# A change to a kernel

A Trainium2 kernel in raw Bass. Each change is traced through the code before it is run; then its result is given, and at the end why.

## The inputs

From the reference program:

~~~python
kernel_name = 'mk_gnn_preln_d4_gnn_r8_78c9fd'
~~~

The reference program's inputs, by name, type and shape:

~~~text
x: float32 [6250, 64]
src: int32 [206250]
dst: int32 [206250]
edge_type_16: int32 [206250]
edge_type_32: int32 [206250]
edge_weight: float32 [206250]
L1_gnn_beta: float32 [2]
L2_gnn_weight: float32 [16, 64, 64]
L3_gnn_basis: float32 [30, 64, 64]
L3_gnn_coeff: float32 [32, 30]
L3_gnn_self_weight: float32 [64, 64]
L3_gnn_bias: float32 [64]
~~~

## The kernel

This version passes the check below. Parts that the changes do not touch are left out, as marked.

~~~python
import concourse.bass as bass
from concourse import mybir
from contextlib import ExitStack
F32 = mybir.dt.float32
BF16 = mybir.dt.bfloat16
I32 = mybir.dt.int32
ALU = mybir.AluOpType
ACT = mybir.ActivationFunctionType
AX = mybir.AxisListType.X
P = 128
ITEMS = 6
RING = 6
LONG = 12
THREE = 3
CREDIT = 16
D = 64
ROW = D + 1
FIELDS = 6
BIG = float(2 ** 100)
# ... lines 20 to 25 stand in the diff
class Plan:
    def __init__(self, nodes, edges, rel_a, rel_b, bases):
        self.nodes, self.edges = nodes, edges
        self.rel_a, self.rel_b, self.bases = rel_a, rel_b, bases
        self.blocks = -(-nodes // P)
        self.last = nodes - (self.blocks - 1) * P
        self.lanes, self.cols = P, -(-edges // P)
        self.full, self.left = edges // self.cols, edges % self.cols
# ... lines 34 to 43 left out
        self.groups = -(-most // ITEMS)
        self.items = self.groups * ITEMS
        assert self.last < P, "a row behind the last node serves the padding"
        self.loops = (self.groups - RING) // RING - 1
        self.loops -= 2 + self.loops % 2
        first = RING * (self.loops + 1)
        for r in range(self.loops):
            assert self.whole_by(r) <= RING * (r + 1)
        self.rest, at = {}, 0
        for r in range(self.loops, self.blocks - 2):
            at = max(self.whole_by(r) - first, at)
# ... lines 55 to 57 left out
        assert at <= self.groups - first
        self.ends_last = range(self.blocks - 2, self.blocks)
    def whole_by(self, r):
        return self.groups if r >= self.blocks - 2 else -(-(-(-(r + 1) * self.items // (self.blocks - 1))) // ITEMS)
# ... lines 62 to 64 left out
class At:
    def __init__(self, g):
        self.g = g
        self.turn, self.part = g // LONG, g % LONG // RING
        self.rnd, self.slot = g // RING, g % RING
        self.two, self.three = g % 2, g % 3
class Piece:
    def __init__(self, rnd, slot):
        self.g, self.slot, self.two = rnd * TURNS + slot, slot, slot % 2
def gnn_program(nc, x, src, dst, type_a, type_b, weight, beta, w_a, basis, coeff, w_self, bias, out):
    pl = Plan(x.shape[0], src.shape[0], w_a.shape[0], coeff.shape[0], basis.shape[0])
    NB, LANES, COLS, NI, NG = pl.blocks, pl.lanes, pl.cols, pl.items, pl.groups
    CH = pl.stage
    FULL = NB - 1
    def scratch(name, shape, dt=F32):
        return nc.dram_tensor(name, shape, dt).ap()
    bins_dst = scratch("bins_dst", (P * NI, FIELDS), I32)
    tables = [scratch(f"table{k}", (NB * P, D if k == 0 else ROW)) for k in range(3)]
    table_a = scratch("table_a", (NB * P * pl.rel_a, D))
    table_b = scratch("table_b", (NB * P * pl.rel_b, D))
    rel_w = scratch("rel_w", (pl.rel_b, D, D))
# ... lines 86 to 91 stand in the diff
            return ctx.enter_context(nc.sbuf_tensor(name, shape, dt))
        def sem(name):
            return ctx.enter_context(nc.semaphore(name))
        WCOLS = (pl.rel_a + pl.rel_b + 1) * D
        ZW = max(8 * COLS, 2 * NB * D + NB * ROW + (RING + 2) * ITEMS * ROW,
                 2 * NB * D + WCOLS)
        Z = sb("Z", [P, ZW])
        PAIR = ITEMS * ROW
        SPAN = (NB + ITEMS - 1) * ROW
        pay_d = sb("pay_d", [P, max(COLS * (FIELDS + 1), 2 * SPAN + CHUNK, NB * ROW + 8 * 512)], I32)
        PC = pl.piece
        weights = sb("weights", [P, max(3 * WCOLS // 2, COLS)])
        pd = sb("pd", [P, max(NI * FIELDS, 2 * D * D)], I32)
        def zcol(k, dt=F32):
            return Z[0:LANES, k * COLS:(k + 1) * COLS].bitcast(dt) if dt != F32 else Z[0:LANES, k * COLS:(k + 1) * COLS]
        src_c, dst_c, typ_c = zcol(0, I32), zcol(1, I32), zcol(2, I32)
        wgt_c, pos_c, tmp_c, earlier = zcol(3), zcol(5), zcol(6), zcol(7)[0:NB, :]
        bin_c, hot_c = zcol(4, BF16)[:, 0:COLS], zcol(4, BF16)[:, COLS:2 * COLS]
        tmp_i, lane_i = zcol(6, I32), zcol(5, I32)
# ... lines 111 to 113 left out
        typ_b = weights[0:LANES, 0:COLS].bitcast(I32)
# ... lines 115 to 119 left out
        assert o + 2 * PC * NB <= NI * FIELDS
        exp_3 = Z[:, COLS:COLS + 3 * COLS // 2].bitcast(BF16).rearrange("p (k c) -> p k c", k=3)
        low_c, high_c = hot_c, bin_c
        item_tmp = Z[:, 6 * COLS:6 * COLS + NI]
        slot_d = sb("slot_d", [P, 2, CH, FIELDS + 1], I32)
        PADS = max(c for c in range(1, 300) if NI % c == 0)
        pads = sb("pads", [P, PADS * FIELDS], I32)
        padi = pads[:, :].rearrange("p (n f) -> p n f", f=FIELDS)
        padf = pads[:, :].bitcast(F32).rearrange("p (n f) -> p n f", f=FIELDS)
        pdi = pd[:, 0:NI * FIELDS].rearrange("p (n f) -> p n f", f=FIELDS)
        pdf = pd[:, 0:NI * FIELDS].bitcast(F32).rearrange("p (n f) -> p n f", f=FIELDS)
# ... lines 131 to 142 left out
        rows = Z[:, o:o + RING * ITEMS * ROW].rearrange("p (s j f) -> p s j f", s=RING, j=ITEMS)
# ... lines 144 to 173 left out
        before = sb("before", [P, P])
# ... lines 175 to 194 left out
        cand = sb("cand", [P, P])
        node_max = sb("node_max", [P, P])
# ... lines 197 to 266 left out
        p_pair = ps[:, 3:6, 0:ITEMS * ROW]
# ... lines 268 to 282 left out
        RUNS = [min(THREE, CH - c) for c in range(0, CH, THREE)]
        RUN_COLS, LAST_RUN = [sum(RUNS[k::2]) for k in range(2)], (len(RUNS) - 1) % 2
# ... lines 285 to 295 left out
        table_made, table_stored = sem("table_made"), sem("table_stored")
# ... lines 297 to 300 left out
        blk_steps = [sem(f"blk_step{k}") for k in range(1, 16)]
        blk_root = sem("blk_root")
        blk_turned, ht_kept = sem("blk_turned"), sem("ht_kept")
        self_made, part_made, part_kept = sem("self_made"), sem("part_made"), sem("part_kept")
        half_stored = [sem(f"half_stored{h}") for h in range(4)]
        half_gathered = [sem(f"half_gathered{s}") for s in range(RING)]
# ... lines 307 to 312 stand in the diff
        dst_rows, multiplied, dotted, scored, scored_b = sem("dst_rows"), sem("multiplied"), sem("dotted"), sem("scored"), sem("scored_b")
        spread, group_max, max_made, top_made, risen = sem("spread"), sem("group_max"), sem("max_made"), sem("top_made"), sem("risen")
        keep_made, edge_max, shift_made, exp_made = sem("keep_made"), sem("edge_max"), sem("shift_made"), sem("exp_made")
        msg_made, summed = sem("msg_made"), sem("summed")
        tile_cleared, mass_made = sem("tile_cleared"), sem("mass_made")
        lift_made, low_made = sem("lift_made"), sem("low_made")
        added = sem("added")
        def done(n):
            return n + 1 + CREDIT
        EDGE, AGNN, PLAIN = "edge", "agnn", "plain"
        class Pass:
            def __init__(self, kind, every, gather, column=0, table=None):
                self.p = every
                self.kind, self.column, self.table = kind, column, table
                self.every = every * NG
                self.gather = gather * NG
                self.nth = gather
                self.softmax, self.scaled = kind == AGNN, kind != PLAIN
# ... lines 331 to 336 stand in the diff
        def packed(at, j):
            two = at.known[j // 2]
            return (two - (two >> 12) * 4096, two >> 12)[j % 2]
        def first_place(at):
            return packed(at, 0).with_bounds(min_val=0, max_val=(NB - 1) * ROW)
        def offset_of(at, j):
            return packed(at, j).with_bounds(min_val=0, max_val=j * ROW) if j else 0
        def read_places(eng, at, words):
            at.known = nc.values_load_multi_w_load_instructions(
                packs[0:1, bass.ds(at.g * (ITEMS // 2), words)], engines=[eng.engine], min_val=0, max_val=2 ** 24 - 1,
                skip_runtime_bounds_check_because="places of blocks, packed")[1]
        def run_pass(eng, steps, count=NG, blocks=None):
            low, high = min(o for o, _ in steps), max(o for o, _ in steps)
            first = -low + RING
            assert first + RING * pl.loops + high <= count
            def turn(i):
                for off, step in steps:
                    if 0 <= i + off < count:
                        step(At(i + off))
            for i in range(-high, first):
                turn(i)
            for t in range(pl.loops):
                for k in range(RING):
                    turn(first + t * RING + k)
                    for step in blocks.get(k, ()):
                        step(Rank(t, t * RING + (RING - 1)))
            for j, i in enumerate(range(first + RING * pl.loops, count - low)):
                turn(i)
                for r, k in pl.rest.get(j, ()):
                    for step in blocks.get(k, ()):
                        step(Rank(r, pl.whole_by(r) - 1, r - pl.loops + 1))
            for r in pl.ends_last:
                for k in range(RING):
                    for step in blocks.get(k, ()):
                        step(Rank(r, NG - 1, r - pl.loops + 1))
        def run_pieces(eng, step):
            with eng.Fori(0, COLS // PC // TURNS) as t:
                for k in range(TURNS):
                    step(Piece(t, k))
# ... lines 376 to 378 left out
        WIDTH = {2: 256, 3: 512}
        PARTS = {2: pl.rel_a * D // WIDTH[2], 3: pl.rel_b * D // WIDTH[3]}
        HALVES = {2: pl.rel_a * D // 512, 3: pl.rel_b * D // 512}
# ... lines 382 to 396 left out
        def table_stores(k):
            return 16 * (1 + k * NB)
# ... lines 399 to 407 left out
        def _(sp):
# ... lines 409 to 422 left out
            sp.dma_start(bins_dst.rearrange("(p k n) f -> p k (n f)", p=P, n=PADS),
                         pads[:, :].unsqueeze(1).to_broadcast([P, NI // PADS, PADS * FIELDS])).then_inc(pads_stored, 16)
            sp.dma_start(basis_sb, basis.rearrange("b i o -> b (i o)")).then_inc(loaded_basis, 16)
            sp.dma_start(coeff_t[:, :], coeff.rearrange("r b -> b r"), allow_slow_non_contiguous=True).then_inc(loaded_basis, 16)
            sp.dma_start(bias_sb[:, :], bias.unsqueeze(0).to_broadcast([P, D])).then_inc(loaded_small, 16)
            sp.dma_start(beta_sb[:, :], beta.unsqueeze(0).to_broadcast([P, 2])).then_inc(loaded_small, 16)
            def stage(n, s):
                sp.dma_start(slot_d[0:LANES, s, :, :], payd[:, bass.ds((n * 2 + s) * CH, CH), :]).then_inc(staged[s], 16)
            for part, end in enumerate(pl.ends):
                sp.wait_ge(pay_ready, part + 1)
                first = pl.ends[part - 1] if part else 1
# ... lines 434 to 436 left out
                with sp.Fori(0, end - first) as t:
                    for s in range(2):
                        sp.wait_ge(scattered[s][LAST_RUN], (t + first) * (16 * RUN_COLS[LAST_RUN]))
                        stage(t + first, s)
# ... lines 441 to 446 left out
            sp.dma_start(pd[:, 0:NI * FIELDS], bins_dst.rearrange("(p n) f -> p (n f)", p=P)).then_inc(bins_loaded_d, 16)
            sp.wait_ge(local_kept, LOCAL_TURNS)
            sp.dma_start(locals_[0:FULL_TURNS * P * P].rearrange("(c n l) -> n c l", n=P, l=P), local_t[:, 0:FULL_TURNS, :]).then_inc(local_stored, 16)
            if NI % P:
                sp.dma_start(locals_[FULL_TURNS * P * P:NI * P].rearrange("(n l) -> n l", l=P),
                             local_t[0:NI % P, FULL_TURNS, :]).then_inc(local_stored, 16)
            sp.wait_ge(local_stored, LOCAL_STORES)
            def node_of(r):
                return nc.values_load_multi_w_load_instructions(
                    node_of_rank[0:1, r:r + 1], engines=[sp.engine], min_val=0, max_val=(NB - 1) * P,
                    skip_runtime_bounds_check_because="nodes of blocks")[1][0]
            sp.wait_ge(table_made, 1)
            for r in range(FULL):
                known = node_of(r).with_bounds(min_val=0, max_val=(NB - 2) * P)
                sp.dma_start(x_sb[:, r, :], x[bass.ds(known, P), :]).then_inc(x_reloaded, 16)
            sp.dma_start(x_sb[0:pl.last, FULL, :], x[FULL * P:, :]).then_inc(x_reloaded, 16)
# ... lines 463 to 468 stand in the diff
                    sp.dma_start(local_row[:, s, :], locals_[s * CHUNK:(s + 1) * CHUNK].unsqueeze(0).to_broadcast([P, CHUNK])).then_inc(local_loaded[s], 16)
            def store_rows(p, r):
                rank = Rank(r, 0, max(r - pl.loops + 1, 0))
# ... lines 472 to 505 stand in the diff
                if r < FULL:
# ... lines 507 to 512 stand in the diff
            nc.gpsimd.iota(iota[:, :], pattern=[[1, WIDE]], base=0, channel_multiplier=0,
                           allow_small_or_imprecise_dtypes=True).then_inc(iota_made, 1)
            nc.gpsimd.iota(lane[:, :], pattern=[[0, 1]], base=0, channel_multiplier=1,
                           allow_small_or_imprecise_dtypes=True).then_inc(iota_made, 1)
            g = nc.gpsimd
            g.memset(padi[:, :, 0], pl.nodes)
# ... lines 519 to 523 left out
            def scatter(n, s):
                pool.wait_ge(staged[s], (n + 1) * 16)
                for c in range(CH):
                    run, last = c // THREE, c % THREE == THREE - 1 or c == CH - 1
                    if last and run:
                        pool.wait_ge(scattered[s][(run - 1) % 2], (n * RUN_COLS[(run - 1) % 2] + sum(RUNS[(run - 1) % 2:run:2])) * 16)
                    elif last and n + s:
                        pool.wait_ge(scattered[1 - s][LAST_RUN], (n + s) * RUN_COLS[LAST_RUN] * 16)
                    nc.gpsimd.indirect_dma_start(
                        bins_dst, bass.IndirectOffsetOnAxis(ap=slot_d[0:LANES, s, c, FIELDS:FIELDS + 1], axis=0),
# ... lines 534 to 541 left out
            def gather(ps_):
                used = msg_made if ps_.scaled else summed
                width = ROW if ps_.softmax else D
                for g in range(NG):
                    at, ago = At(g), At(g - 1) if g else None
                    pool.wait_ge(used, done(g + (ps_.gather if ps_.scaled else ps_.every) - RING))
                    for j in range(ITEMS):
# ... lines 549 to 555 stand in the diff
                                (half_gathered if j < THREE else gathered)[at.slot], 16)
            pool.wait_ge(bins_loaded_d, 16)
            for k, ps_ in enumerate([p_edge] + p_agnn):
                pool.wait_ge(table_stored, table_stores(k))
                gather(ps_)
            for k, ps_ in enumerate(p_plain):
                for h in range(HALVES[k + 2]):
                    pool.wait_ge(half_stored[h], 16 * NB * (k + 1 if h < HALVES[2] else 1) + 1)
                gather(ps_)
        @block.scalar
        def _(act):
            for s in (hot_t_made, hot_32_made, pen_made, fallen, keep_made, exp_made, mass_made):
                act.sem_inc(s, CREDIT + NG)
# ... lines 569 to 582 left out
            def work(ps_):
                e = ps_.every
                def penalty(at):
                    act.wait_ge(local_loaded[at.part], 16 * ((ps_.p - 1) * LOADS[at.part] + at.turn + 1))
                    nc.scalar.activation(pen_t[:, at.slot, :], local_row[:, at.part, at.slot * ITEMS * P:(at.slot + 1) * ITEMS * P],
                                         ACT.Abs, bias=less_lane[:, 0:1], scale=BIG).then_inc(pen_made, 1)
                def narrow_hots(at):
                    act.wait_ge(pen_made, done(e + at.g))
                    nc.scalar.activation(hot_t[:, at.slot, :, :].rearrange("p j e -> p (j e)"), pen_t[:, at.slot, :], ACT.Relu,
                                         bias=ones[:, 0:1], scale=-1.0 / BIG).then_inc(hot_t_made, 1)
                def wide_hots(at):
                    act.wait_ge(dst_rows, done(e + at.g - 2))
                    nc.scalar.activation(hot_32[:, at.two, :, :].rearrange("p j e -> p (j e)"), pen_t[:, at.slot, :], ACT.Relu,
                                         bias=ones[:, 0:1], scale=-1.0 / BIG).then_inc(hot_32_made, 1)
                def exponentials(at):
                    act.wait_ge(shift_made, done(e + at.g))
                    nc.scalar.activation(p_exp[:, at.two, :], shifted[:, at.two, :], ACT.Exp).then_inc(exp_made, 1)
                    nc.scalar.activation(msg[:, at.two, :, D], shifted[:, at.two, :], ACT.Exp).then_inc(mass_made, 1)
                def falls(at):
                    act.wait_ge(risen, done(e + at.g))
                    nc.scalar.activation(fall[:, at.two, :], rise[:, at.three, :], ACT.Relu, scale=-1.0).then_inc(fallen, 1)
                def factors(at):
                    act.wait_ge(fallen, done(e + at.g))
                    nc.scalar.activation(keep[:, at.slot, :], fall[:, at.two, :], ACT.Exp, scale=-1.0).then_inc(keep_made, 1)
                def tile_clear(at):
                    if at.g > 1:
                        act.wait_ge(added, done(e + at.g - 2))
                        nc.scalar.copy(p_items[at.two].rearrange("p (j f) -> p j f", j=ITEMS),
                                       zeros[:, 0:ROW].unsqueeze(1).to_broadcast([P, ITEMS, ROW])).then_inc(tile_cleared, 1)
# ... lines 612 to 646 left out
                def part_copied(c):
                    def one(at):
                        act.wait_ge(part_made, part_of(p, at, c + 1))
                        half = c * WIDTH[p] // 512
                        if spare_of(at) == 0 and c * WIDTH[p] % 512 == 0:
                            act.wait_ge(half_stored[half], (at.n + (p == 3 and half < HALVES[2]) * NB) * 16 + 1)
# ... lines 653 to 692 left out
            act.dma_start(tables[0].rearrange("(b p) f -> p b f", p=P), tab_0).then_inc(table_stored, 16)
# ... lines 694 to 698 left out
        def _(dve):
            for s in (factor_kept, hot_f_made, msg_made, added):
                dve.sem_inc(s, CREDIT)
            for s in (multiplied, dotted, scored, group_max, max_made, top_made, risen, shift_made, scored_b, lift_made, low_made):
                dve.sem_inc(s, CREDIT + NG)
# ... lines 704 to 750 left out
            def hot_col(turn, b, cut):
                dve.wait_ge(hot_col_used, turn - TURNED + CREDIT + 1)
                v.tensor_scalar(hot_cols[turn % TURNED][:, cut], bin_c[:, cut], float(b), None, ALU.is_equal).then_inc(hot_col_made, 1)
# ... lines 754 to 776 left out
            is_wide = nc.values_load_multi_w_load_instructions(
                wide[0:1, 0:1], engines=[dve.engine], min_val=0, max_val=1,
                skip_runtime_bounds_check_because="the result of a comparison")[1][0]
            with dve.If(is_wide == 1):
                dve.wait_ge(hot_col_used, WIDE_AT + CREDIT)
                dve.wait_ge(loaded_src, EACH)
                for k, (keys, less) in enumerate(((src_c, out_w), (dst_c, in_w))):
# ... lines 784 to 787 left out
                    with dve.Fori(0, NB) as b:
                        turn = k * NB + b
                        with dve.Fori(0, P) as n:
# ... lines 791 to 797 left out
                            v.reduce_max(cand[:, bass.ds(n, 1)], tmp_c, AX).then_inc(reduced, 1)
                            dve.wait_ge(reduced, i + 1)
                        v.engine_nop().then_inc(cand_made, 1)
                        dve.wait_ge(cand_turned, turn + 1)
                        v.reduce_max(block_max[:, :], p_max[:, 0:P], AX).then_inc(block_max_made, 1)
                        dve.wait_ge(block_max_made, turn + 1)
                        dve.wait_ge(node_max_spread, turn + 1)
                        v.tensor_copy(node_max[:, :], p_max[:, 0:P]).then_inc(node_max_kept, 1)
                        dve.wait_ge(node_max_kept, turn + 1)
# ... lines 807 to 837 left out
            for part, (start, end) in enumerate(zip([0] + pl.ends, pl.ends)):
# ... lines 839 to 849 left out
                def take_ranks(b):
                    turn = part * NB + b
                    dve.wait_ge(hot_col_used, NB + turn + CREDIT + 1)
                    if turn:
                        dve.wait_ge(ranks_taken, turn)
                    v.tensor_tensor(pos_c[:, cut], pos_c[:, cut], p_rank[:, turn % 2, 0:n], ALU.max).then_inc(ranks_taken, 1)
# ... lines 856 to 908 left out
            def piece(at):
# ... lines 910 to 916 left out
                v.tensor_tensor(parted[:, at.slot, 0:PC * 3 * NB].rearrange("p (c k b) -> p c k b", c=PC, k=3),
# ... lines 918 to 940 left out
            def work(ps_):
                e = ps_.every
                link(v.tensor_copy(numbers_2 if ps_.softmax else numbers_7, iota[:, 0:P]))
                def items(a, at):
                    return a[:, bass.ds(at.g * ITEMS, ITEMS)]
                def one_hots(at):
                    nodes = items(ps_.local, at).unsqueeze(2).to_broadcast([P, ITEMS, P])
                    every = (numbers_2 if ps_.softmax else numbers_7).unsqueeze(1).to_broadcast([P, ITEMS, P])
                    if ps_.softmax:
                        dve.wait_ge(summed, done(e + at.g - 3))
                        v.tensor_tensor(hot_f[:, at.three, :, :], every, nodes, ALU.is_equal).then_inc(hot_f_made, 1)
                    else:
                        dve.wait_ge(summed, done(e + at.g - 3))
                        v.tensor_tensor(hot_d[:, at.three, :, :], every, nodes, ALU.is_equal).then_inc(hot_f_made, 1)
                    if ps_.kind == EDGE:
# ... lines 956 to 962 stand in the diff
                                    ALU.mult).then_inc(multiplied, 1)
                def dot_products(at):
                    dve.wait_ge(multiplied, done(e + at.g))
                    v.reduce_sum(dot[:, at.two, :], prod[:, at.two, :, :], AX).then_inc(dotted, 1)
                def scores(at):
                    dve.wait_ge(dotted, done(e + at.g))
                    v.tensor_tensor(score[:, at.three, :], dot[:, at.two, :], rows[:, at.slot, :, D], ALU.mult).then_inc(scored, 1)
                def lifts(at):
                    dve.wait_ge(scored, done(e + at.g))
                    v.tensor_scalar(lifted[:, at.two, :], score[:, at.three, :], lift[:, ps_.nth - 1:ps_.nth], None,
                                    ALU.add).then_inc(lift_made, 1)
                def hot_scores(at):
                    dve.wait_ge(lift_made, done(e + at.g))
                    v.tensor_tensor(hot_score[:, at.two, :, :], hot_f[:, at.three, :, :],
                                    lifted[:, at.two, :].unsqueeze(2).to_broadcast([P, ITEMS, P]), ALU.mult).then_inc(scored_b, 1)
                def group_maxima(at):
                    dve.wait_ge(spread, done(e + at.g))
                    v.reduce_max(gmax[:, at.two, :].rearrange("p (a j) -> p a j", a=2),
                                 p_v[:, :, 0:HALF * P].rearrange("p a (j e) -> p a j e", j=HALF), AX).then_inc(group_max, 1)
                def lowers(at):
                    dve.wait_ge(group_max, done(e + at.g))
                    v.tensor_scalar(lowered[:, at.two, :], gmax[:, at.two, :], lift[:, ps_.nth - 1:ps_.nth], None,
                                    ALU.subtract).then_inc(low_made, 1)
                def run_at(at, k):
                    k = (at.slot * ITEMS + k) % (RING * ITEMS)
                    return run[:, k:k + 1]
                def new_maxima(at):
                    o = at.slot * ITEMS
                    dve.wait_ge(low_made, done(e + at.g))
                    v.tensor_tensor_scan(run[:, o:o + ITEMS], items(fresh_b[:, 0, :], at), lowered[:, at.two, :], run_at(at, -1),
                                         ALU.add, ALU.max).then_inc(max_made, 1)
                def tops(at):
                    o = at.slot * ITEMS
                    back = slice(o + ITEMS - 2, o - 1 if o else None, -1)
                    dve.wait_ge(max_made, done(e + at.g))
                    v.tensor_tensor_scan(run[:, back], items(fresh_b[:, 1, :], at)[:, 0:ITEMS - 1], run[:, back], run_at(at, ITEMS - 1),
                                         ALU.add, ALU.max).then_inc(top_made, 1)
                def rises(at):
                    dve.wait_ge(top_made, done(e + at.g))
                    v.tensor_tensor(rise[:, at.three, :], run_at(at, -1), run_at(at, 0), ALU.subtract).then_inc(risen, 1)
                def less_maxima(at):
                    dve.wait_ge(edge_max, done(e + at.g))
                    v.tensor_tensor(shifted[:, at.two, :], score[:, at.three, :], p_tops[1 - at.two], ALU.subtract).then_inc(shift_made, 1)
                def messages(at):
                    if ps_.softmax:
                        dve.wait_ge(exp_made, done(e + at.g))
                        to, factor = msg[:, at.two, :, :], p_exp[:, at.two, :]
# ... lines 1010 to 1016 stand in the diff
                                    factor.unsqueeze(2).to_broadcast([P, ITEMS, D]), ALU.mult).then_inc(msg_made, 1)
                def sums_added(at):
                    dve.wait_ge(added, done(e + at.g - 1))
                    read_places(dve, at, 1)
                    dve.wait_ge(summed, done(e + at.g))
                    of_blocks = acc[:, bass.ds(first_place(at), PAIR)]
                    v.scalar_tensor_tensor(out=of_blocks, in0=of_blocks, scalar=keep[:, at.slot, :],
# ... lines 1024 to 1026 left out
                def x_of(rank):
                    return x_flat[:, bass.ds(rank.n * D, D)]
                def whole(rank):
                    rank.place = rank.n * ROW
                    dve.wait_ge(added, done(e + rank.last))
                    return acc[:, bass.ds(rank.place, D)], acc[:, bass.ds(rank.place + D, 1)]
                def cleared(rank, k):
                    of_block = acc[:, bass.ds(rank.place, ROW)]
# ... lines 1035 to 1042 left out
                def row_free(rank):
                    dve.wait_ge(table_stored, (rank.n * 16 if not rank.spare else 0) + table_stores(p))
                def with_factor(rank, k, column):
                    if ps_.softmax:
# ... lines 1047 to 1051 left out
                    then(rank, k + 1, v.tensor_scalar(tabs[:, rank.spare, D:ROW], blk_c[:, 3:4], beta_sb[:, column:column + 1], None, ALU.mult))
                def unit_row(rank, k):
                    to = unit[:, bass.ds(rank.place, D)]
# ... lines 1055 to 1134 left out
                def direct_sums(at):
                    dve.wait_ge(added, done(e + at.g - 1))
                    read_places(dve, at, 1)
                    dve.wait_ge(summed, done(e + at.g))
# ... lines 1139 to 1143 left out
                elif ps_.kind == EDGE:
                    dve.wait_ge(table_made, 1)
                    dve.wait_ge(table_stored, 16)
# ... lines 1147 to 1187 left out
            for h in range(HALVES[2]):
                dve.wait_ge(half_stored[h], 16 * NB + 1)
            v.memset(rows[:, :, :, D], 1.0).then_inc(ones_set, 1)
# ... lines 1191 to 1193 left out
        def _(pe):
            pe.sem_inc(summed, CREDIT)
            for s in (dst_rows, spread, edge_max):
                pe.sem_inc(s, CREDIT + NG)
# ... lines 1198 to 1218 left out
            is_wide = nc.values_load_multi_w_load_instructions(
                wide[0:1, 0:1], engines=[pe.engine], min_val=0, max_val=1,
                skip_runtime_bounds_check_because="the result of a comparison")[1][0]
            counts(GUARD_AT + 1, WIDE_AT)
            with pe.If(is_wide == 1):
                with pe.Fori(0, 2 * NB) as b:
                    pe.wait_ge(cand_made, b + 1)
                    mm(p_max[:, 0:P], cand[:, :], ident[:, :], start=True, stop=True).then_inc(cand_turned, 1)
# ... lines 1227 to 1235 left out
            for part, (start, end) in enumerate(zip([0] + pl.ends, pl.ends)):
                pe.wait_ge(from_made, part + 1)
                begin, n = start * 2 * CH, (end - start) * 2 * CH
                for b in range(NB):
                    turn = part * NB + b
                    hot = hot_cols[(NB + turn) % TURNED]
                    pe.wait_ge(hot_col_made, NB + turn + 1)
                    if turn > 1:
                        pe.wait_ge(ranks_taken, turn - 1)
# ... lines 1245 to 1276 left out
            def work(ps_):
                e = ps_.every
                def rows_of_destinations(at):
                    read_places(pe, at, ITEMS // 2)
                    pe.wait_ge(hot_32_made, done(e + at.g))
                    if at.g > 2:
                        pe.wait_ge(shift_made, done(e + at.g - 3))
                    for j in range(ITEMS):
                        place = (first_place(at) + offset_of(at, j)).with_bounds(min_val=0, max_val=(NB - 1) * ROW)
                        of_block = unit[:, bass.ds(place, D)]
                        last = mm(p_row[:, at.two, j, :], hot_32[:, at.two, j, :], of_block, start=True, stop=True)
                    last.then_inc(dst_rows, 1)
                def spread_scores(at):
                    pe.wait_ge(scored_b, done(e + at.g))
# ... lines 1291 to 1294 left out
                def maxima_of_edges(at):
                    pe.wait_ge(top_made, done(e + at.g))
                    for j in range(ITEMS):
                        k = at.slot * ITEMS + j
                        last = mm(p_tops[1 - at.two][:, j:j + 1], hot_t[:, at.slot, j, :], run[:, k:k + 1], start=True, stop=True)
# ... lines 1300 to 1302 left out
                def sums_per_item(at):
                    to = p_items[at.two]
                    read_places(pe, at, ITEMS // 2)
                    if at.g < 2:
                        pe.wait_ge(added, done(e + at.g - 2))
                        opened(to)
                        pe.wait_ge(mass_made, done(e + at.g))
                    else:
                        pe.wait_ge(tile_cleared, (p - 1) * (NG - 2) + at.g - 1)
                    pe.wait_ge(msg_made, done(ps_.gather + at.g))
                    for j in range(ITEMS):
                        last = mm(to[:, bass.ds(offset_of(at, j), ROW)], hot_f[:, at.three, j, :], msg[:, at.two, j, :],
                                  start=False, stop=at.g > 1 or j == ITEMS - 1, skip_group_check=at.g > 1)
                    last.then_inc(summed, 1)
                def sums_per_node(at):
                    if not ps_.scaled:
                        pe.wait_ge(hot_f_made, done(e + at.g))
                    read_places(pe, at, ITEMS // 2)
                    pe.wait_ge(added, done(e + at.g - 3))
                    opened(p_pair[:, at.three, :])
                    if ps_.scaled:
# ... lines 1324 to 1330 stand in the diff
                                  start=False, stop=j == ITEMS - 1)
                    last.then_inc(summed, 1)
                p = ps_.p
                def turn_block(rank):
                    turned = OPS[p] - (p == 3)
                    pe.wait_ge(blk_step(turned), step_of(p, rank, turned))
                    if p == 2:
# ... lines 1338 to 1351 left out
                def part_product(c):
                    n = len(p_part[p])
                    ago = n if c >= n else c + PARTS[p] - max(q for q in range(PARTS[p]) if q % n == c)
                    def one(rank):
                        pe.wait_ge(ht_kept, block_of(p, rank) + 1)
                        pe.wait_ge(part_kept, part_of(p, rank, c + 1 - ago))
# ... lines 1358 to 1364 left out
                if ps_.softmax:
# ... lines 1366 to 1408 left out
~~~

## The check

Each version is built for the chip and then run in the instruction-level simulator with its race detector on. The run must end, and the outputs must be finite and agree with the reference within bounds. A version can fail by a data race, a semaphore race, a deadlock, NaN or inf, wrong values, a read of memory that it has not written, or a refusal by the build. The simulator fills memory that was never written with NaN and refuses most reads of bytes that still belong to an earlier tile. The race detector takes semaphore waits and drains, with what follows from them, as order. Queue order serves between TensorE's matmuls and transposes, except in the row-tile case below; on another engine it does not order a compute instruction's write after an earlier compute instruction's read, whatever the distance. It also counts as data races, when nothing orders them, two engines on one PSUM bank and 32-partition quadrant, reads included; two matmuls from different row tiles of one tiling mode into one bank and quadrant; and two Pool instructions in which different Q7 cores both read or both write the same 16 partitions, the cores being counted from each operand's start partition. A wait on an engine's compute instruction covers its earlier compute instructions. Most reads of SBUF or PSUM bytes last written under another tensor's name are refused, padding included.

## Change 1, to the kernel above

~~~diff
--- before.py
+++ after.py
@@ -20,6 +20,7 @@
 MARK = float(2 ** 20)
 LN_EPS = 1e-5
 TURNS = 4
+BATCH = 8
 NORM_EPS = 1e-12
 TINY = 2e-38
 RANGE = 40.0
@@ -86,6 +87,9 @@
     CHUNK = RING * ITEMS * P
     FULL_TURNS = NI // P
     locals_ = scratch("locals_", ((FULL_TURNS + 1) * P * P,), BF16)
+    FIRST = (25, 25, 30, 28, 21)
+    TAKEN = [range(first, NG - 20, 2 * RING) for first in FIRST]
+    fetched = scratch("fetched", (sum(len(t) for t in TAKEN), P, ROW))
     ctx = ExitStack()
     with ctx:
         def sb(name, shape, dt=F32):
@@ -307,6 +311,9 @@
         gathered = [sem(f"gathered{s}") for s in range(RING)]
         local_turned, local_kept, local_stored = sem("local_turned"), sem("local_kept"), sem("local_stored")
         local_loaded = [sem("local_loaded0"), sem("local_loaded1")]
+        indices_loaded = sem("indices_loaded")
+        row_fetched = [sem(f"row_fetched{k}") for k in range(10)]
+        ring_filled = sem("ring_filled")
         hot_t_made, hot_32_made, pen_made, fallen = sem("hot_t_made"), sem("hot_32_made"), sem("pen_made"), sem("fallen")
         hot_f_made = sem("hot_f_made")
         factor_kept = sem("factor_kept")
@@ -331,6 +338,12 @@
                 self.local = pdf[:, :, 1]
             def gathers(self, at):
                 return self.nth * -(-(NG - at.slot) // RING) + at.rnd
+        def taken_before(ps_, at):
+            return sum(1 for q in range(ps_.p + 1) for g in TAKEN[q] if g % RING == at.slot and (q < ps_.p or g <= at.g))
+        def landed(ps_, at):
+            return (ps_.gathers(at) + 1) * (16 * THREE) - 16 * taken_before(ps_, at)
+        def ring_fills(ps_, at):
+            return 16 * (sum(len(TAKEN[q]) for q in range(ps_.p)) + TAKEN[ps_.p].index(at.g) + 1)
         p_edge = Pass(EDGE, 0, 0, 0, tables[0])
         p_agnn = [Pass(AGNN, 1, 1, 0, tables[1]), Pass(AGNN, 2, 2, 0, tables[2])]
         p_plain = [Pass(PLAIN, 3, 3, 4, table_a), Pass(PLAIN, 4, 4, 5, table_b)]
@@ -463,6 +476,44 @@
             def chunk(every, c, s, size):
                 sp.wait_ge(pen_made, done(every + (c - 1) * RING - 1))
                 sp.dma_start(local_row[:, s, 0:size], locals_[bass.ds(c * CHUNK, size)].unsqueeze(0).to_broadcast([P, size])).then_inc(local_loaded[s], 16)
+            index_of = [cand, node_max]
+            def indices(ps_):
+                groups = TAKEN[ps_.p]
+                step = 2 * RING * ITEMS
+                first = groups[0] * ITEMS + ITEMS - 1
+                of_items = bins_dst.rearrange("(l i) f -> i l f", l=P)[first:first + (len(groups) - 1) * step + 1:step, :, ps_.column]
+                sp.dma_start(index_of[ps_.p % 2][0:len(groups), :].bitcast(I32), of_items,
+                             allow_slow_non_contiguous=True).then_inc(indices_loaded, 16)
+            def half_fetched(ps_, turn):
+                t, half = turn // 2, turn % 2
+                if t >= len(TAKEN[ps_.p]):
+                    return
+                if turn == 0:
+                    sp.wait_ge(indices_loaded, 16 * (ps_.p + 1))
+                    if ps_.scaled:
+                        sp.wait_ge(table_stored, table_stores(ps_.p))
+                    else:
+                        for h in range(HALVES[ps_.p - 1]):
+                            sp.wait_ge(half_stored[h], 16 * NB * (ps_.p - 2 if h < HALVES[2] else 1) + 1)
+                n = sum(len(TAKEN[q]) for q in range(ps_.p)) + t
+                width = ROW if ps_.softmax else D
+                for first in range(half * P // 2, (half + 1) * P // 2, BATCH):
+                    known = nc.values_load_multi_w_load_instructions(
+                        index_of[ps_.p % 2][t:t + 1, first:first + BATCH].bitcast(I32), engines=[sp.engine], min_val=0,
+                        max_val=ps_.table.shape[0] - 1, skip_runtime_bounds_check_because="rows of edges or the row of the padding")[1]
+                    for k in range(BATCH):
+                        sp.dma_start(fetched[n, first + k:first + k + 1, 0:width],
+                                     ps_.table[bass.ds(known[k], 1), :]).then_inc(row_fetched[n % 10], 16)
+            def into_ring(ps_, turn):
+                t = turn // 2 - 1
+                if turn % 2 or not 0 <= t < len(TAKEN[ps_.p]):
+                    return
+                at = At(TAKEN[ps_.p][t])
+                n = sum(len(TAKEN[q]) for q in range(ps_.p)) + t
+                width = ROW if ps_.softmax else D
+                sp.wait_ge(row_fetched[n % 10], (n // 10 + 1) * P * 16)
+                sp.wait_ge(msg_made if ps_.scaled else summed, done(at.g + (ps_.gather if ps_.scaled else ps_.every) - RING))
+                sp.dma_start(rows[:, at.slot, ITEMS - 1, 0:width], fetched[n, :, 0:width]).then_inc(ring_filled, 16)
             def first_chunks(every):
                 sp.wait_ge(pen_made, done(every - 1))
                 for s in range(2):
@@ -472,34 +523,53 @@
                 known = node_of(r)
                 sp.wait_ge(blk_step(OPS[p]), step_of(p, rank, OPS[p]))
                 sp.dma_start(tables[p + 1][bass.ds(known, P), :], tabs[:, rank.spare, :]).then_inc(table_stored, 16)
-            def store_halves(p, r):
+            def store_halves(p, r, chunk_between=None):
                 rank = Rank(r, 0, max(r - pl.loops + 1, 0))
                 view = (table_a, table_b)[p - 2].rearrange("(n r) f -> n (r f)", n=NB * P)
                 known = node_of(r)
                 for h in range(HALVES[p]):
+                    if h and chunk_between:
+                        chunk(*chunk_between)
                     sp.wait_ge(part_kept, part_of(p, rank, (h + 1) * 512 // WIDTH[p]))
                     sp.dma_start(view[bass.ds(known, P), h * 512:(h + 1) * 512],
                                  stg[p - 2][spare_of(rank)][:, h * 512:(h + 1) * 512]).then_inc(half_stored[h], 16)
+            def chunk_of(every, c):
+                return every, c, c % 2, min(CHUNK, NI * P - c * CHUNK)
             first_chunks(NG)
+            indices(p_edge)
             for r in range(NB):
                 store_rows(0, r)
+                into_ring(p_edge, r)
+                if r == 1:
+                    indices(p_agnn[0])
+                half_fetched(p_edge, r)
             chunks = -(-NG // RING)
-            for c in range(2, chunks):
-                chunk(NG, c, c % 2, min(CHUNK, NI * P - c * CHUNK))
-                store_rows(1, c - 2)
-            for r in range(chunks - 2, NB - 2):
+            chunk(*chunk_of(NG, 2))
+            for r in range(NB - 2):
+                if r + 3 < chunks:
+                    chunk(*chunk_of(NG, r + 3))
                 store_rows(1, r)
+                into_ring(p_agnn[0], r)
+                if r == 1:
+                    indices(p_agnn[1])
+                half_fetched(p_agnn[0], r)
             first_chunks(2 * NG)
             for r in range(NB - 2, NB):
                 store_rows(1, r)
-            for c in range(2, chunks):
-                chunk(2 * NG, c, c % 2, min(CHUNK, NI * P - c * CHUNK))
-                if c >= 3:
-                    store_halves(2, c - 3)
-            for r in range(chunks - 3, NB):
-                store_halves(2, r)
+            for c in range(2, 4):
+                chunk(*chunk_of(2 * NG, c))
+            for r in range(NB):
+                store_halves(2, r, chunk_of(2 * NG, r + 4) if r + 4 < chunks else None)
+                into_ring(p_agnn[1], r)
+                if r == 1:
+                    indices(p_plain[0])
+                half_fetched(p_agnn[1], r)
             for r in range(NB):
                 store_halves(3, r)
+                into_ring(p_plain[0], r)
+                if r == 1:
+                    indices(p_plain[1])
+                half_fetched(p_plain[0], r)
             for r in range(NB):
                 known = node_of(r).with_bounds(min_val=0, max_val=(NB - 2) * P) if r < FULL else None
                 sp.wait_ge(blk_step(OPS[4]), step_of(4, Rank(r, 0), OPS[4]))
@@ -507,6 +577,8 @@
                     sp.dma_start(out[bass.ds(known, P), :], x_sb[:, r, :]).then_inc(out_stored, 16)
                 else:
                     sp.dma_start(out[FULL * P:, :], x_sb[0:pl.last, FULL, :]).then_inc(out_stored, 16)
+                into_ring(p_plain[1], r)
+                half_fetched(p_plain[1], r)
             sp.wait_ge(out_stored, 16 * NB)
         @block.gpsimd
         def _(pool):
@@ -549,7 +621,9 @@
                         if j == THREE - 1 and ago:
                             pool.wait_ge(half_gathered[ago.slot], (ps_.gathers(ago) + 1) * (16 * THREE))
                         if j == ITEMS - 1 and ago:
-                            pool.wait_ge(gathered[ago.slot], (ps_.gathers(ago) + 1) * (16 * THREE))
+                            pool.wait_ge(gathered[ago.slot], landed(ps_, ago))
+                        if j == ITEMS - 1 and g in TAKEN[ps_.p]:
+                            continue
                         nc.gpsimd.indirect_dma_start(
                             rows[:, at.slot, j, 0:width], None, ps_.table,
                             bass.IndirectOffsetOnAxis(ap=pdi[:, g * ITEMS + j, ps_.column:ps_.column + 1], axis=0)).then_inc(
@@ -956,7 +1030,9 @@
                         v.tensor_copy(p_factor[:, at.three, :], items(pdf[:, :, 3], at)).then_inc(factor_kept, 1)
                 def multiply(at):
                     dve.wait_ge(half_gathered[at.slot], (ps_.gathers(at) + 1) * (16 * THREE))
-                    dve.wait_ge(gathered[at.slot], (ps_.gathers(at) + 1) * (16 * THREE))
+                    dve.wait_ge(gathered[at.slot], landed(ps_, at))
+                    if at.g in TAKEN[ps_.p]:
+                        dve.wait_ge(ring_filled, ring_fills(ps_, at))
                     if at.g < 3:
                         dve.wait_ge(dst_rows, done(e + at.g))
                     v.tensor_tensor(prod[:, at.two, :, :], rows[:, at.slot, :, 0:D], p_row[:, at.two, :, :],
@@ -1010,7 +1086,9 @@
                     else:
                         to, factor = msg_d[:, at.three, :, :], p_factor[:, at.three, :]
                         dve.wait_ge(half_gathered[at.slot], (ps_.gathers(at) + 1) * (16 * THREE))
-                        dve.wait_ge(gathered[at.slot], (ps_.gathers(at) + 1) * (16 * THREE))
+                        dve.wait_ge(gathered[at.slot], landed(ps_, at))
+                        if at.g in TAKEN[ps_.p]:
+                            dve.wait_ge(ring_filled, ring_fills(ps_, at))
                         v.tensor_copy(to[:, :, D], items(pdf[:, :, 2], at))
                         dve.wait_ge(factor_kept, done(at.g))
                     v.tensor_tensor(to[:, :, 0:D], rows[:, at.slot, :, 0:D],
@@ -1324,7 +1402,9 @@
                         pe.wait_ge(msg_made, done(ps_.gather + at.g))
                     else:
                         pe.wait_ge(half_gathered[at.slot], (ps_.gathers(at) + 1) * (16 * THREE))
-                        pe.wait_ge(gathered[at.slot], (ps_.gathers(at) + 1) * (16 * THREE))
+                        pe.wait_ge(gathered[at.slot], landed(ps_, at))
+                        if at.g in TAKEN[ps_.p]:
+                            pe.wait_ge(ring_filled, ring_fills(ps_, at))
                     for j in range(ITEMS):
                         given = msg_d[:, at.three, j, :] if ps_.scaled else rows[:, at.slot, j, :]
                         last = mm(p_pair[:, at.three, bass.ds(offset_of(at, j), ROW)], hot_d[:, at.three, j, :], given,
~~~

### Trace

1. The hunks, in order.
 - `BATCH = 8`.
 - `FIRST`, `TAKEN`, and the DRAM scratch `fetched`, one [P, ROW] entry per taken group.
 - Semaphores `indices_loaded`, ten `row_fetched`, and `ring_filled`.
 - `taken_before`, `landed`, `ring_fills`: new wait values for `gathered[slot]` and `ring_filled`.
 - SP helpers `indices` (DMA into `cand`/`node_max`), `half_fetched` (128 row DMAs per taken group, 64 per turn), `into_ring` (writes `rows[:, slot, 5, :]`).
 - `store_halves` gains a chunk load between halves; the SP loops are rebuilt.
 - The output loop gains fetches.
 - Pool drops gather j = 5 of taken groups.
 - DVE `multiply`, DVE `messages` and PE `sums_per_node` wait on `landed` and `ring_filled`.

2. Indices. Does the DRAM slice name the same words as the replaced gather? The gather uses `pdi[:, g * ITEMS + j, column]`, and pd was loaded with partition-major items. The new view is `(l i) f -> i l f`, first item 25·6+5 = 155, step 2·6·6 = 72, which is 12 groups. Row t, lane l is item (25+12t)·6+5 of lane l. For pd Pool waits on `bins_loaded_d`, and nothing printed writes pd after that load, so those words in pd are the raw bins words. They match.

3. Storage for the indices. Shown writers and readers of `cand` and `node_max` are in the `If` of DVE and PE, before the ranks. SP reaches `indices(p_edge)` after `table_made`, `local_stored` and `blk_step`-side preparation, far behind that branch. `node_max` is written under its own name, then bitcast; rows 0..len-1 are written before any load. Even passes reuse `cand`: pass 2's indices are issued in pass 1 at r = 1, after pass 0's last `into_ring` waited all `row_fetched`. Those DMAs used the registers loaded from `cand`, so the loads are before the overwrite. The same holds for `node_max`.

4. `indices_loaded`. Can two increments mix? Turn 0 of pass p waits 16(p+1), and the next `indices` is issued at r == 1. One DMA is in flight at a time; closed.

5. Fetch counts. Each n issues 2·64 = 128 DMAs, each adding 16 to `row_fetched[n % 10]`; the wait is `(n // 10 + 1) * P * 16`: 2048 for n = 0, 4096 for n = 10. n = 10 is issued only after n = 0's wait, so no partial total can serve. The Trainium skill's warning on two DMAs sharing a semaphore is met, since the full sum is awaited. Row widths: tables[0] and the plain tables are 64 wide, tables[1..2] are 65, and `width` agrees.

6. Are the source tables complete? Pass 0 waits 16. Pass 1 waits 16(1+NB). Pass 3 waits 16·NB+1 on HALVES[2]; pass 4 waits 32·NB+1 for shared halves, 16·NB+1 for others. These are Pool's own values. Can a new store, such as `store_rows(1, 0)` before `half_fetched(p_agnn[0], 0)`, supply a missing part? That store waits a block of pass 1, which needs gathers that Pool issued after the same wait. The older stores have landed; closed.

7. `gathered`. Slot 1, pass 0: group 1 expects 48, 7 expects 96, 13 expects 144, 19 expects 192, 25 expects 240−16 = 224. Pool makes 4·48+32 = 224. Group 31 expects 288−16 = 272, group 37 expects 336−32 = 304; both match. In pass 2 (first 30, slot 0) slot 1 still subtracts the passes 0 and 1 terms, as q < p counts all. Pool's wait for `ago` stands before its `continue`, so it still runs.

8. Ring slot. `into_ring` waits `done(g - 6 + gather)` on `msg_made`, or `summed` in plain passes, the condition Pool uses. The last reader of rows in scaled passes is `messages`, in plain passes the PE product. The next Pool gather into (slot, 5) waits for g's reader, which itself waited `ring_filled`. In plain passes column D stays 1.0, since width is 64. No unordered pair.

9. `ring_filled`. Value 16 × index. Fill t+1 is issued after reader of group g+6, past reader of g which waited fill t. The increments are ordered; across passes the same wait serves.

10. Deadlock in the block stores. At r = 2t+2 SP first waits block r and then fills group 25+12t. In the looped part block r runs during turns i = first+6r..first+6r+5, with first = −low+6: for t = 0, i = −low+18..−low+23. Group 25 is wanted at i = 25 − off. So block 2's last step must precede the stage that wants group 25. The step offsets and the k of the last block operation are left out. The distinct values 25, 25, 30, 28, 21 leave more room where halves are stored late and less for the output. In the `rest` part a block follows turn −low+whole_by(r) or a later one, since `at` never falls, and whole_by(r) ≤ 6(r+1) is asserted for looped ranks; in this kernel blocks come no later per group there. Nothing printed makes a cycle.

11. Is every taken group served? 25+12t < NG−20 gives r = 2t+2 < NG/6 − 5.5. The assert ties NG/(NB−1) to about 6 at most, so r lies below NB−5. For 21 the bound is NG/6 − 4.8. All fills fall before the final two ranks, which run only after all groups.

12. Chunks, pass 1. Chunk 2, then r+3 at turn r, waiting pen of group 6r+11, before row r. Block r needs earlier rows only, already issued. Chunks total at most about NB−1, so all are loaded, each once.

13. Chunks, pass 2. Chunks 2 and 3, then r+4 inside `store_halves`, `if h and chunk_between`. This loads the chunk once only if HALVES[2] is 2; with 1 it is never loaded, with 3 it is loaded twice. `WIDTH[2] = 256`, four `half_stored` and the tests `h < HALVES[2]` fit 2 and 4. Chunk r+4 waits pen of group 6r+17 while half 1 of block r is unstored. ACT's copy for block r+1 waits that half, so pen(6r+17) must come earlier on ACT. Penalty is presumably ACT's furthest-ahead stage; with a span of 5 its turn is at k = 0 of iteration r+1. Order inside that turn is left out, so this stays open but not shown to fail.

14. Legality. The DMAs go DRAM to DRAM or DRAM to SBUF on SP, with no cast. `indices` moves 4-byte runs, len·128 of them, far below 65,535 per engine. Register loads start at partition t. Twelve more semaphores: the total is in left-out lines.

15. Weighing. Counts, lifetimes and sources close. The riskiest access is `sp.dma_start(rows[:, at.slot, ITEMS - 1, 0:width], ...)`, closed by SP's `msg_made`/`summed` wait before it and `ring_filled` before the readers. The residual danger is a cycle through SP's queue in steps 10 and 13. Forecast: the version passes, with a deadlock as the main alternative.

Verdict before the run: it passes the check (chance of passing: 66 in 100).

### Result

The version passed the check.

## Why change 1 passed

A near version failed with a semaphore race:

~~~text
SemaphoreRace: SP (I-612) waits for semaphore $215 indices_loaded >= 16, which can be met by SP (I-600) (incremented it to 16) and also by SP (I-601) (incremented it to 32): on hardware the wait may pass after either.
~~~

From that version to this one (the hunks that bear on the fault; 8 others are left out):

~~~diff
--- before.py
+++ after.py
@@ -531,8 +538,9 @@
             first_chunks(NG)
             indices(p_edge)
-            indices(p_agnn[0])
             for r in range(NB):
                 store_rows(0, r)
                 into_ring(p_edge, r)
+                if r == 1:
+                    indices(p_agnn[0])
                 half_fetched(p_edge, r)
             chunks = -(-NG // RING)
@@ -543,5 +551,5 @@
                 store_rows(1, r)
                 into_ring(p_agnn[0], r)
-                if r == 0:
+                if r == 1:
                     indices(p_agnn[1])
                 half_fetched(p_agnn[0], r)
@@ -554,5 +562,5 @@
                 store_halves(2, r, chunk_of(2 * NG, r + 4) if r + 4 < chunks else None)
                 into_ring(p_agnn[1], r)
-                if r == 0:
+                if r == 1:
                     indices(p_plain[0])
                 half_fetched(p_agnn[1], r)
@@ -560,5 +568,5 @@
                 store_halves(3, r)
                 into_ring(p_plain[0], r)
-                if r == 0:
+                if r == 1:
                     indices(p_plain[1])
                 half_fetched(p_plain[0], r)
~~~

The easiest break is the shared `indices_loaded`. `half_fetched` waits `16 * (ps_.p + 1)` at turn 0, so the next index load's increment must be ordered after that wait, or after the increments that the wait counts. Here it is issued under `if r == 1:`, after turn 0 at r = 0 has passed that wait. At most one increment of 16 is outstanding: pass 0 waits for 16, and the load that brings 32 is queued later on SP.

The near version put `indices(p_edge)` and `indices(p_agnn[0])` back to back before the loop. They are the only loads on `indices_loaded` queued before the wait for 16, so they are I-600 and I-601, and that wait is I-612. The later passes used `if r == 0:` ahead of `half_fetched`, the same fault one pass on (not run separately). The rule is in the message: either DMA may meet the wait. The Trainium skill agrees that two DMAs in flight on one semaphore can fill each other's count, because up to 16 engines finish independently. Rows of `cand` could then be read before they land.

Change 1 also keeps SP's fill off `gathered`, which Pool increments. `ring_filled` counts only SP fills, and `landed` subtracts 16 per dropped gather: 240 − 16 = 224 for group 25. No run shows what the shared count would have done.

On a chip. No chip run of this version is shown, and a pass in the simulator leaves that open.

The trace in hindsight. The forecast was right. Step 4 decided it: one index DMA in flight at a time, exactly what the near version lacked. Steps 5, 7, 8 and 9 closed the other new counts; 2048, 4096, 224, 272 and 304 recount correctly. Step 10 is false in "The distinct values 25, 25, 30, 28, 21": 25 stands twice, so there are four different values. Step 3 puts `blk_step`-side preparation before `indices(p_edge)`, but the first printed `blk_step` wait on SP is in `store_rows`, which runs after it; the printed waits on `local_stored` and `table_made` do come before. Step 10 leaned on unprinted step offsets; step 13 on a guessed span of 5; step 14 left the semaphore total open. The pass settles, for the simulator, the deadlock doubts of steps 10 and 13, the chunk count of step 13 and the semaphore total.

To carry over. When successive DMA loads share one semaphore under cumulative waits, check that each load's increment is ordered after the wait for the previous total, or after the increments which that wait counts, not merely that the totals add up.
